# A change to a kernel

A Trainium2 kernel in raw Bass. Each change is traced through the code before it is run; then its result is given, and at the end why.

## The inputs

The reference program's inputs, by name, type and shape:

~~~text
L0_attn_hidden_states: float32 [2, 512, 256]
L0_attn_Wq: float32 [256, 2048]
L0_attn_Wk: float32 [256, 2048]
L0_attn_Wv: float32 [256, 2048]
L0_attn_Wo: float32 [2048, 256]
L0_attn_bo: float32 [256]
L0_ffn_router_w: float32 [256, 8]
L0_ffn_gate_w: float32 [8, 256, 256]
L0_ffn_up_w: float32 [8, 256, 256]
L0_ffn_down_w: float32 [8, 256, 256]
L0_ffn_shared_gate_w: float32 [256, 256]
L0_ffn_shared_up_w: float32 [256, 256]
L0_ffn_shared_down_w: float32 [256, 256]
L1_attn_Wqkv: float32 [256, 384]
L1_attn_bqkv: float32 [384]
L1_attn_Wo: float32 [256, 256]
L1_attn_bo: float32 [256]
L1_ffn_router_w: float32 [256, 8]
L1_ffn_gate_w: float32 [8, 256, 256]
L1_ffn_up_w: float32 [8, 256, 256]
L1_ffn_down_w: float32 [8, 256, 256]
L1_ffn_shared_gate_w: float32 [256, 256]
L1_ffn_shared_up_w: float32 [256, 256]
L1_ffn_shared_down_w: float32 [256, 256]
~~~

## The kernel

This version passes the check below. Parts that the changes do not touch are left out, as marked.

~~~python
from contextlib import ExitStack
import concourse.bass as bass
from concourse import mybir
F32 = mybir.dt.float32
F32R = mybir.dt.float32r
BF16 = mybir.dt.bfloat16
I32 = mybir.dt.int32
U32 = mybir.dt.uint32
ALU = mybir.AluOpType
ACT = mybir.ActivationFunctionType
AX = mybir.AxisListType
P = 128
B, S, D = 2, 512, 256
NT = B * S // P
TB = S // P
KC = D // P
EPS = 1e-5
INNER = 2048
SL = 512
NS = INNER // SL
CH = SL // P
HC = 64
E, F = 8, 256
FC = F // P
NR = NT + E - 1
NSF = 4
NU = NT + NR
def routed(u):
    return u - NSF if NSF <= u < NSF + NR else None
def shared_tile(u):
    return u if u < NSF else u - NR
NQ, NKV, HD = 32, 8, 8
GH = NQ // NKV
QKV = HD * (NQ + 2 * NKV)
KEND = HD * (NQ + NKV)
HW = 64
MAXAT = 6 * HD
VW = 32
NG = B * NKV
SCALE = float(1.0 / HD ** 0.5)
def build(nc, a, out, phases=4):
    ctx = ExitStack()
    with ctx:
        def sem(name):
            return ctx.enter_context(nc.semaphore(name))
        arena_at = [0]
        names = {}
        def at(name, shape, dt, where):
            n = 1
            for d in shape[1:]:
                n *= d
            size = n * (2 if dt == BF16 else 4)
            t = nc.alloc_sbuf_tensor_at(name, shape, dt, offset=where[0])
            where[0] += (size + 31) // 32 * 32
            assert where[0] <= LIMIT, (name, where[0], LIMIT, here[0])
            return t
        base = nc.sbuf_base
        LIMIT = nc.sbuf_usable_end
        fence = ctx.enter_context(nc.sbuf_tensor("arena", [P, (LIMIT - base - 256) // 4], F32))
# ... lines 60 to 92 left out
        xT_hi = at("xT_hi", [P, KC, B * S], F32R, in_xT)
        xT_lo = at("xT_lo", [P, KC, B * S], F32R, in_y)
        xn_hi = at("xn_hi", [P, NT, D], F32R, l0)
        xn_lo = at("xn_lo", [P, NT, D], F32R, l0)
        wk_f, wq_f, wv_f = (at(n, [P, KC, SL], F32, l0) for n in ("wk_f", "wq_f", "wv_f"))
        wo_f = at("wo_f", [P, CH, D], F32, l0)
        wk_hi, wk_lo, wq_hi, wq_lo = (at(n, [P, KC, SL], F32R, l0) for n in ("wk_hi", "wk_lo", "wq_hi", "wq_lo"))
        k_hi = [at(f"k_hi{b}", [P, TB, SL], F32R, l0) for b in range(B)]
        k_lo = [at(f"k_lo{b}", [P, TB, SL], F32R, l0) for b in range(B)]
# ... lines 102 to 171 left out
        psum = ctx.enter_context(nc.psum_tensor("psum", [P, 8 * 512], F32))
        ps = [psum[:, i * 512:(i + 1) * 512] for i in range(8)]
        sorted_x = [nc.dram_tensor(f"sorted_x{l}", [NR * P, D], F32).ap() for l in range(2)]
        sorted_y = [nc.dram_tensor(f"sorted_y{l}", [NR * P, D], F32).ap() for l in range(2)]
# ... lines 176 to 182 left out
        xn_ready, xT_made, xT_ready = sem("xn_ready"), sem("xT_made"), sem("xT_ready")
# ... lines 184 to 186 left out
        w_loaded = {n: sem(f"w_loaded_{n}") for n in ("k", "q", "v", "o")}
        w_hi_ready, w_lo_ready = ({n: sem(f"w_{p}_{n}") for n in "kq"} for p in ("hi", "lo"))
        split_hi, split_lo, xT_lo_ready = sem("split_hi"), sem("split_lo"), sem("xT_lo_ready")
        product = sem("product")
        act_done, dve_done = sem("act_done"), sem("dve_done")
        ksum_ready = sem("ksum_ready")
# ... lines 193 to 198 left out
        def trio(name):
            return [sem(f"{name}{l}") for l in range(2)]
# ... lines 201 to 222 left out
        def split_mm(o, lhs, rhs, start, stop, **kw):
            nc.tensor.matmul(o, lhs[0], rhs[0], start=start, stop=False, **kw)
            nc.tensor.matmul(o, lhs[0], rhs[1], start=False, stop=False, **kw)
            return nc.tensor.matmul(o, lhs[1], rhs[0], start=False, stop=stop, **kw)
        HEAD = [("Q", 0, j) for j in range(2, CH)] + [("G", 0, c) for c in range(KC)] + [("S", 0, 0)]
        HEAD += [("KV", 0, 0)] + [("G", 1, c) for c in range(KC)] + [("N", 0, 0)]
        HEAD += [("Q", 1, 0), ("Q", 1, 1), ("S", 1, 0), ("Q", 1, 2), ("Q", 1, 3), ("KV", 1, 0), ("N", 1, 0)]
        TAIL = [("BC", 0, 0), ("KVO", 0, 0), ("K+", 0, 0), ("BC", 0, 1), ("KVO", 0, 1), ("K+", 0, 1), ("BC", 0, 2),
# ... lines 231 to 234 left out
        STREAM = [(0, ("K", b, t)) for b in range(B) for t in range(TB)] + [(0, ("Q", 0, j)) for j in range(2)]
# ... lines 236 to 239 left out
        PRODUCTS = [x_ for x_ in STREAM if x_[1][0] != "OUT"]
        BY_ACT = [x_ for x_ in PRODUCTS if x_[1][0] in ("K", "G", "Q", "KVO")]
        BY_DVE = [x_ for x_ in PRODUCTS if x_[1][0] in ("K", "S", "KV", "N", "KVO", "BC")]
        BANKS = 4
        def made(s, n):
            return PRODUCTS.index((s, n)) + 1
        def act_through(s, n):
            return BY_ACT.index((s, n)) + 1
        def dve_through(s, n):
            return BY_DVE.index((s, n)) + 1
        def bank(s, n):
            return ps[PRODUCTS.index((s, n)) % BANKS]
        acc = [[ps[4 + 2 * b + i] for i in range(2)] for b in range(B)]
        NORMS = 8
        def load(eng, dst, src, s):
            return eng.dma_start(dst, src).then_inc(s, 16)
        def sync_program(sp):
            xv = a["L0_attn_hidden_states"].rearrange("b (t p) d -> p (b t) d", p=P)
            for half in range(2):
                load(sp, x[:, half * TB:(half + 1) * TB, :], xv[:, half * TB:(half + 1) * TB, :], x_loaded)
            cols = {n: a[f"L0_attn_W{n}"].rearrange("(c p) n -> p c n", p=P) for n in "kqv"}
            rows = a["L0_attn_Wo"].rearrange("(j p) n -> p j n", p=P)
            stage = {"k": wk_f, "q": wq_f, "v": wv_f, "o": wo_f}
            for s in range(NS):
                if s:
                    sp.wait_ge(w_hi_ready["k"], s)
                    sp.wait_ge(w_lo_ready["k"], s)
                load(sp, stage["k"][:], cols["k"][:, :, s * SL:(s + 1) * SL], w_loaded["k"])
                if s:
                    sp.wait_ge(w_hi_ready["q"], s)
                    sp.wait_ge(w_lo_ready["q"], s)
                load(sp, stage["q"][:], cols["q"][:, :, s * SL:(s + 1) * SL], w_loaded["q"])
                if s:
                    sp.wait_ge(product, made(s - 1, ("KV", 1, 0)))
                load(sp, stage["v"][:], cols["v"][:, :, s * SL:(s + 1) * SL], w_loaded["v"])
                if s:
                    sp.wait_ge(product, made(s - 1, ("KVO", 1, 1)))
                load(sp, stage["o"][:], rows[:, s * CH:(s + 1) * CH, :], w_loaded["o"])
                if s == 0:
                    small_loads(sp)
# ... lines 280 to 290 left out
        def small_loads(sp):
            for dst, name in ((bo0, "L0_attn_bo"), (bo1, "L1_attn_bo")):
                load(sp, dst[:], a[name].partition_broadcast(P), small_loaded)
            sp.wait_ge(consts, N_CONSTS)
            for l in range(2):
                load(sp, router[l][:, :, 0:E], a[f"L{l}_ffn_router_w"].rearrange("(c p) n -> p c n", p=P), small_loaded)
            for l in range(2):
                for i in range(NR):
                    load(sp, sorted_x[l][i * P:(i + 1) * P, :], zeros[:], zeroed)
        SMALL = 16 * 4
        def shared_loads(sp, l):
            pre = f"L{l}_ffn_"
            if l:
                sp.wait_ge(gu_made[0], NU)
                sp.wait_ge(d_made[0], NU)
            for i, n in enumerate(("gate", "up")):
                load(sp, shared_gu[:, :, i * F:(i + 1) * F], a[f"{pre}shared_{n}_w"].rearrange("(c p) f -> p c f", p=P),
                     shared_w[l])
            load(sp, shared_d[:], a[f"{pre}shared_down_w"].rearrange("(c p) f -> p c f", p=P), shared_w[l])
# ... lines 310 to 319 left out
            def fetch(r):
                if r >= 4:
                    sp.wait_ge(xgT_made[l], r - 3)
                load(sp, xg[r % 4][:], sorted_x[l][r * P:(r + 1) * P, :], xg_loaded[l][r % 4])
            for r in range(NR + 5):
                if r < NR:
                    fetch(r)
                if r >= 5:
                    o = r - 5
                    sp.wait_ge(yr_ready[l], NSF + o + 1)
                    load(sp, sorted_y[l][o * P:(o + 1) * P, :], yr[o % 4][:], yr_stored[l][o % 4])
        N_CONSTS = 13
        def gpsimd_program(pool):
            g = nc.gpsimd
            count = [0]
            def link(ins):
                count[0] += 1
                ins.then_inc(pool_chain, 1)
                pool.wait_ge(pool_chain, count[0])
            g.memset(zeros[:], 0.0).then_inc(consts, 1)
            g.memset(ones[:], 1.0).then_inc(consts, 1)
            g.memset(mhalf[:], -0.5).then_inc(consts, 1)
            link(g.memset(ident[:], 0.0))
            g.affine_select(out=ident[:], in_=ident[:], compare_op=ALU.not_equal, fill=1.0, base=0,
                            pattern=[[-1, P]], channel_multiplier=1).then_inc(consts, 1)
            for half in range(2):
                pool_rstd(pool, 0, 0, half)
            link(g.memset(below[:], 1.0))
            g.affine_select(out=below[:], in_=below[:], compare_op=ALU.is_gt, fill=0.0, base=0,
                            pattern=[[1, P]], channel_multiplier=-1).then_inc(consts, 1)
            link(g.memset(pick[:], 0.0))
            for t in range(TB):
                ins = g.affine_select(out=pick[:], in_=pick[:], compare_op=ALU.not_equal, fill=1.0, base=-32 * t,
                                      pattern=[[-2, CH], [-1, 2], [0, P // 2]], channel_multiplier=1)
                if t < TB - 1:
                    link(ins)
            ins.then_inc(consts, 1)
            link(g.memset(up_to[:], 1.0))
            g.affine_select(out=up_to[:], in_=up_to[:], compare_op=ALU.is_ge, fill=0.0, base=0,
                            pattern=[[1, E], [-1, E]], channel_multiplier=0).then_inc(consts, 1)
            kw = dict(channel_multiplier=0, allow_small_or_imprecise_dtypes=True)
            g.iota(rows_at[:], pattern=[[P, NT]], base=0, **kw).then_inc(consts, 1)
            g.iota(tile_no[:], pattern=[[1, 16]], base=0, **kw).then_inc(consts, 1)
            g.iota(rank_key[:], pattern=[[-1, E]], base=E, **kw).then_inc(consts, 1)
            g.memset(onesb[:], 1.0).then_inc(consts, 1)
            for l in range(2):
                g.memset(router[l][:], 0.0).then_inc(consts, 1)
            pool_l0(pool, link)
            for p in range(1, phases):
                norms = [(1, p - 1, 0), (1, p - 1, 1), (0, p, 0), (0, p, 1)]
                for of, block_, half in norms if p != 3 else [norms[i] for i in (0, 2, 1, 3)]:
                    pool_rstd(pool, of, block_, half)
                if p == 2:
                    pool_l1_loop(pool, link)
                if p != 2:
                    pool_moe(pool, p // 2)
            for half in range(2):
                pool_rstd(pool, 1, phases - 1, half)
        def pool_rstd(pool, of, p, half):
            sl = slice(half * TB, (half + 1) * TB)
            n = 2 * p + half
            pool.wait_ge(consts, 3)
            pool.wait_ge(var_ready[of], 2 * (n + 1))
            nc.gpsimd.tensor_tensor(rstd[of][:, sl], var[of][:, sl], mhalf[:, sl], ALU.pow).then_inc(rstd_ready[of], 1)
            pool.wait_ge(rstd_ready[of], 2 * n + 1)
            nc.gpsimd.tensor_tensor(shift[of][:, sl], nmean[of][:, sl], rstd[of][:, sl],
                                    ALU.mult).then_inc(rstd_ready[of], 1)
        def pool_l1(pool):
            g = nc.gpsimd
            g.memset(vals[:], 0.0).then_inc(l1_consts, 1)
            g.memset(ks[1][:].bitcast(F32), 0.0).then_inc(l1_consts, 1)
            for b in range(B):
                g.memset(qs[b][:, :, :, MAXAT:HW].bitcast(F32), 0.0).then_inc(l1_consts, 1)
            pool.wait_ge(l1_consts, 4)
            for ver in range(2):
                at_ = ver * HW + MAXAT
                g.memset(ks[1][:, :, :, ver, at_:at_ + 3], 1.0).then_inc(l1_consts, 1)
            g.memset(vals[:, :, :, HD:HD + 1], 1.0).then_inc(l1_consts, 1)
        def pool_l0(pool, link):
            g = nc.gpsimd
            stage = {"k": (wk_f, wk_hi, wk_lo), "q": (wq_f, wq_hi, wq_lo)}
            def weight_lo(n, s):
                full, hi, lo = stage[n]
                if s:
                    pool.wait_ge(product, made(s - 1, (n.upper(), 1, TB - 1)))
                pool.wait_ge(w_hi_ready[n], s + 1)
                g.tensor_tensor(lo[:], full[:], hi[:].bitcast(F32), ALU.subtract).then_inc(w_lo_ready[n], 1)
            weight_lo("k", 0)
            for half in range(2):
                sl = slice(half * TB, (half + 1) * TB)
                pool.wait_ge(split_hi, half + 1)
                g.tensor_tensor(xn_lo[:, sl], xn[:, sl], xn_hi[:, sl].bitcast(F32), ALU.subtract).then_inc(split_lo, 1)
            weight_lo("q", 0)
            for s in range(NS):
                for b in range(B):
                    pool.wait_ge(dve_done, dve_through(s, ("K", b, TB - 1)))
                    hi, lo = k_hi[b][:].bitcast(F32), k_lo[b][:].bitcast(F32)
                    if s or b:
                        pool.wait_ge(product, made(s, ("S", 0, 0)) if b else made(s - 1, ("S", 1, 0)))
                    link(g.tensor_tensor(ksum_t[:], hi[:, 0:2], hi[:, 2:4], ALU.add))
                    link(g.tensor_tensor(rest_of(lo)[0], lo[:, 0], lo[:, 1], ALU.add))
                    link(g.tensor_tensor(ksum_t[:, 1], ksum_t[:, 0], ksum_t[:, 1], ALU.add))
                    link(g.tensor_tensor(ksum_t[:, 0], lo[:, 2], lo[:, 3], ALU.add))
                    link(g.tensor_tensor(ksum_t[:, 0], ksum_t[:, 0], ksum[:], ALU.add))
                    g.tensor_tensor(ksum[:], ksum_t[:, 0], ksum_t[:, 1], ALU.add).then_inc(ksum_ready, 1)
                if s + 1 < NS:
                    weight_lo("k", s + 1)
                    weight_lo("q", s + 1)
        def rest_of(_):
            return [ksum[:]]
        def pool_moe(pool, l):
            g = nc.gpsimd
            pool.wait_ge(zeroed, 16 * 2 * NR)
            pool.wait_ge(slot_ready[l], 1)
            for t in range(NT):
                pool.wait_ge(scaled[l], t + 1)
                g.indirect_dma_start(sorted_x[l][:, :], bass.IndirectOffsetOnAxis(ap=slot[:, t:t + 1], axis=0),
                                     xn[:, t, :], None).then_inc(scattered[l], 16)
            if l == 0 and phases > 2:
                pool_l1(pool)
            for i in range(4):
                n = len([r for r in range(NR) if r % 4 == i])
                pool.wait_ge(yr_stored[l][i], 16 * n)
            for t in range(NT):
                g.indirect_dma_start(y[:, t, :], None, sorted_y[l][:, :],
                                     bass.IndirectOffsetOnAxis(ap=slot[:, t:t + 1], axis=0)).then_inc(gathered[l][t], 16)
        def vector_program(dve):
            v = nc.vector
            count = [0]
            def link(ins):
                count[0] += 1
                ins.then_inc(dve_chain, 1)
                dve.wait_ge(dve_chain, count[0])
            def mark(ins):
                count[0] += 1
                ins.then_inc(dve_chain, 1)
            def settle():
                dve.wait_ge(dve_chain, count[0])
# ... lines 458 to 462 left out
            def stats(src, half, make=None, y_before=0):
                of = int(src is y)
                tiles = range(half * TB, (half + 1) * TB)
                for t in tiles:
                    if make:
                        for n in ((t, t + 1) if t == tiles[0] else (t + 1,) if t < tiles[-1] else ()):
                            make(n)
                        dve.wait_ge(y_ready, y_before + t + 1)
                    mark(v.bn_stats(stat[:, t, :], src[:, t, :]))
                settle()
                for t in tiles:
                    mark(v.bn_aggr(mv[:, t, :], stat[:, t, :]))
                settle()
                sl = slice(half * TB, (half + 1) * TB)
                v.tensor_scalar(var[of][:, sl], mv[:, sl, 1], EPS, None, ALU.add).then_inc(var_ready[of], 1)
                v.tensor_scalar(nmean[of][:, sl], mv[:, sl, 0], -1.0, None, ALU.mult).then_inc(var_ready[of], 1)
            def close_y(p, half, make_y):
                stats(y, half, make_y, p * NT)
# ... lines 481 to 488 left out
                        ins.then_inc(last_summed, 1)
                    else:
                        mark(ins)
                if p < phases - 1:
                    settle()
                    stats(x, half)
            def residual(p, make_y):
                if p == 2:
                    close_y(p, 1, make_y)
                    close_x(p, 1)
                else:
                    for half in range(2):
                        close_y(p, half, make_y)
                    for half in range(2):
                        close_x(p, half)
            def turn_lo(i):
                dve.wait_ge(xT_ready, i + 1)
                cols = slice(i * 256, (i + 1) * 256)
                v.tensor_tensor(xT_lo[:, :, cols], ps[i][:].rearrange("p (c n) -> p c n", c=KC),
                                xT_hi[:, :, cols].bitcast(F32), ALU.subtract).then_inc(xT_lo_ready, 1)
            for half in range(2):
                dve.wait_ge(x_loaded, 32)
                stats(x, half)
            for half in range(2):
                dve.wait_ge(xn_ready, (half + 1) * TB)
                sl = slice(half * TB, (half + 1) * TB)
                v.tensor_copy(xn_hi[:, sl], xn[:, sl]).then_inc(split_hi, 1)
            for i in range(4):
                turn_lo(i)
            dve.wait_ge(consts, N_CONSTS)
            v.tensor_copy(pick_r[:], pick[:]).then_inc(const_casts, 1)
            dve.wait_ge(split_lo, 2)
            for b in range(B):
                for zero in (nk[b], rec_hi[b], rec_lo[b]):
                    v.memset(zero[:].bitcast(F32), 0.0).then_inc(const_casts, 1)
            dve.wait_ge(const_casts, 12)
            dve_l0(dve, link, mark, settle)
            dve.wait_ge(small_loaded, SMALL)
            def l0_y(t):
                dve.wait_ge(out_done, t // TB + 1)
                v.tensor_tensor(y[:, t, :], acc[t // TB][t % TB // 2][:, t % 2 * D:(t % 2 + 1) * D], bo0[:],
                                ALU.add).then_inc(y_ready, 1)
            residual(0, l0_y)
            for p in range(1, phases):
                make_y = dve_l1(dve, link, mark, settle, close_y, close_x) if p == 2 else dve_moe(dve, link, p // 2)
                residual(p, make_y)
        def dve_l0(dve, link, mark, settle):
            v = nc.vector
            def q_low(s, b, j):
                dve.wait_ge(q_hi_ready, (s * B + b) * CH + j + 1)
                v.tensor_tensor(q_lo[b][:, j], q[b][:, j], q_hi[b][:, j].bitcast(F32), ALU.subtract).then_inc(q_lo_ready, 1)
            for s, n in BY_DVE:
                kind, b, i = n
# ... lines 542 to 544 left out
                else:
                    dve.wait_ge(product, made(s, n))
                if kind == "K":
                    if s:
                        dve.wait_ge(ksum_ready, (s - 1) * B + b + 1)
                    ins = v.scalar_tensor_tensor(k_lo[b][:, i], pt[:], 0.0, k_hi[b][:, i].bitcast(F32),
                                                 ALU.max, ALU.subtract)
                elif kind == "S":
                    ins = v.tensor_tensor(nk[b][:].rearrange("p (j m) -> p j m", j=CH)[:, :, 0:2], pt[:].rearrange("p (j m) -> p j m", j=CH)[:, :, 0:2],
# ... lines 554 to 557 left out
                elif kind == "N":
# ... lines 559 to 561 left out
                    for t in range(TB):
                        rows, cols = slice(t * 32, (t + 1) * 32), slice(t * P, (t + 1) * P)
                        mark(v.tensor_copy(rec_hi[b][rows, cols], rec[rows, :]))
                    settle()
                    for t in range(TB):
                        rows, cols = slice(t * 32, (t + 1) * 32), slice(t * P, (t + 1) * P)
                        v.tensor_tensor(rec_lo[b][rows, cols], rec[rows, :], rec_hi[b][rows, cols].bitcast(F32),
                                        ALU.subtract).then_inc(rec_ready, 1)
                    continue
                elif kind == "KVO":
                    ins = v.tensor_tensor(kvo_lo[b][:, 2 * i:2 * i + 2], pt[:].rearrange("p (j m) -> p j m", j=2),
                                          kvo_hi[b][:, 2 * i:2 * i + 2].bitcast(F32), ALU.subtract)
                else:
                    ins = v.tensor_tensor(q[b][:, i], q[b][:, i], pt[:], ALU.mult)
# ... lines 576 to 581 left out
        def dve_moe(dve, link, l):
# ... lines 583 to 606 left out
            link(v.tensor_reduce(tiles_end[:], cmp[:], AX.X, ALU.add))
            link(v.tensor_tensor(row0[:], tiles_end[:], tiles_of[:], ALU.subtract))
            link(v.tensor_scalar(row0[:], row0[:], float(P), None, ALU.mult))
            link(v.tensor_tensor(place[:], place[:], row0[:].unsqueeze(1).to_broadcast([P, NT, E]), ALU.add))
# ... lines 611 to 621 left out
            for i in range(NU + 2):
# ... lines 623 to 627 left out
                if i >= 2:
                    u = i - 2
                    dve.wait_ge(d_made[l], u + 1)
                    r = routed(u)
                    if r is not None and r >= 4:
                        dve.wait_ge(yr_stored[l][r % 4], 16 * (r // 4))
                    dst = y_shared[:, shared_tile(u), :] if r is None else yr[r % 4][:]
                    v.tensor_copy(dst, ps[6 + u % 2][:, 0:D]).then_inc(yr_ready[l], 1)
            dve.wait_ge(yr_ready[l], NU)
            def moe_y(t):
                dve.wait_ge(gathered[l][t], 16)
                v.tensor_tensor(y[:, t, :], y[:, t, :], y_shared[:, t, :], ALU.add).then_inc(y_ready, 1)
            return moe_y
        def scalar_program(act):
            def turn(p, i):
                act.wait_ge(xT_made, 4 * p + i + 1)
                cols = slice(i * 256, (i + 1) * 256)
                dst = xT_hi if p == 0 else xT
                nc.scalar.activation(dst[:, :, cols], ps[i][:].rearrange("p (c n) -> p c n", c=KC),
                                     ACT.Copy).then_inc(xT_ready, 1)
            def weight_hi(n, s):
                full, hi = {"k": (wk_f, wk_hi), "q": (wq_f, wq_hi)}[n]
                if s:
                    act.wait_ge(product, made(s - 1, (n.upper(), 1, TB - 1)))
                    act.wait_ge(w_lo_ready[n], s)
                act.wait_ge(w_loaded[n], 16 * (s + 1))
                nc.scalar.activation(hi[:], full[:], ACT.Copy).then_inc(w_hi_ready[n], 1)
            def normalise(p):
                for half in range(2):
                    act.wait_ge(rstd_ready[0], 2 * (2 * p + half + 1))
                    for t in range(half * TB, (half + 1) * TB):
                        nc.scalar.activation(xn[:, t, :], x[:, t, :], ACT.Identity, bias=shift[0][:, t:t + 1],
                                             scale=rstd[0][:, t:t + 1]).then_inc(xn_ready, 1)
                    if p:
                        turn(p, 2 * half)
                        turn(p, 2 * half + 1)
            def complete(p):
                for t in range(NT):
                    if p == phases - 1:
                        act.wait_ge(last_summed, t + 1)
                        act.wait_ge(rstd_ready[1], 2 * (2 * p + t // TB + 1))
                    nc.scalar.activation(x[:, t, :], x[:, t, :], ACT.Identity,
                                         bias=shift[1][:, t:t + 1]).then_inc(x_summed, 1)
            normalise(0)
            weight_hi("k", 0)
            weight_hi("q", 0)
            for i in range(4):
                turn(0, i)
            for s, n in PRODUCTS:
                kind, b, i = n
                pt = bank(s, n)
                if (s, n) in BY_ACT:
                    act.wait_ge(product, made(s, n))
                    if kind == "K":
                        if s:
                            act.wait_ge(ksum_ready, (s - 1) * B + b + 1)
                        nc.scalar.activation(k_hi[b][:, i], pt[:], ACT.Relu).then_inc(act_done, 1)
                    elif kind == "G":
                        nc.scalar.activation(kx[:, i], pt[:], ACT.Copy).then_inc(act_done, 1)
                    elif kind == "Q":
                        if s:
                            act.wait_ge(q_lo_ready, ((s - 1) * B + b) * CH + i + 1)
                        nc.scalar.activation(q[b][:, i], pt[:], ACT.Relu).then_inc(act_done, 1)
                    else:
                        nc.scalar.activation(kvo_hi[b][:, 2 * i:2 * i + 2],
                                             pt[:].rearrange("p (j m) -> p j m", j=2), ACT.Copy).then_inc(act_done, 1)
                elif kind == "BC":
                    act.wait_ge(dve_done, dve_through(s, n))
                    nc.scalar.activation(q_hi[b][:, i], q[b][:, i], ACT.Copy).then_inc(q_hi_ready, 1)
                if s + 1 < NS and n == ("K", 1, TB - 1):
                    weight_hi("k", s + 1)
                if s + 1 < NS and n == ("Q", 1, CH - 1):
                    weight_hi("q", s + 1)
            for p in range(1, phases):
                normalise(p)
# ... lines 703 to 705 left out
                else:
                    act_moe(act, p // 2)
                if p == 1 and phases > 2:
                    act.wait_ge(gu_made[0], NU)
                    nc.scalar.activation(ks0[:].bitcast(F32).rearrange("p t g v n -> p (t g v n)").rearrange(
# ... lines 711 to 732 left out
                    nc.scalar.activation(hT[u % 2][:], ps[4 + u % 2][:, 0:F].rearrange("p (c n) -> p c n", c=FC),
                                         ACT.Copy).then_inc(hT_ready[l], 1)
                r = i + 2 - NSF
                if 0 <= r < NR:
                    act.wait_ge(xgT_made[l], r + 1)
                    if r >= 2:
                        act.wait_ge(gu_made[l], i + 1)
                    nc.scalar.activation(xgT[r % 2][:], ps[r % 2][:, 0:D].rearrange("p (c n) -> p c n", c=KC),
                                         ACT.Copy).then_inc(xgT_ready[l], 1)
        def tensor_program(pe):
            mm = nc.tensor.matmul
            def turn_x(p):
                if p == 0:
                    pe.wait_ge(consts, 4)
                for i in range(4):
                    for t in (2 * i, 2 * i + 1):
                        pe.wait_ge(xn_ready, NT * p + t + 1)
                        for c in range(KC):
                            last = nc.tensor.transpose(ps[i][:, c * 256 + t % 2 * P:c * 256 + (t % 2 + 1) * P],
                                                       xn[:, t, c * P:(c + 1) * P], ident[:])
                    last.then_inc(xT_made, 1)
            turn_x(0)
            pe.wait_ge(xT_lo_ready, 4)
            pe_l0(pe)
            for p in range(1, phases):
                turn_x(p)
                if p == 2:
                    pe_l1(pe)
                else:
                    pe_moe(pe, p // 2)
        def pe_l0(pe):
            mm = nc.tensor.matmul
            def out_mm(s, b, t, j):
                o = acc[b][t // 2][:, t % 2 * D:(t % 2 + 1) * D]
                tok = slice(t * P, (t + 1) * P)
                return split_mm(o, (q_hi[b][:, j, tok], q_lo[b][:, j, tok]), (kvo_hi[b][:, j], kvo_lo[b][:, j]),
                                start=(s == 0 and j == 0 and t % 2 == 0), stop=(s == NS - 1 and j == CH - 1),
                                skip_group_check=True)
            for s, n in STREAM:
                kind, b, i = n
                if kind == "OUT":
# ... lines 774 to 779 left out
                    else:
                        if i == 0:
                            pe.wait_ge(dve_done, dve_through(s, ("KVO", 1, 1)))
                        pe.wait_ge(q_lo_ready, (s * B + 1) * CH + i + 1)
                        for t in range(TB):
                            last = out_mm(s, 1, t, i)
                    if s == NS - 1 and i == TB - 1:
                        last.then_inc(out_done, 1)
                    continue
                pos = PRODUCTS.index((s, n))
                if pos >= BANKS:
                    before = PRODUCTS[pos - BANKS]
                    if before in BY_DVE:
                        pe.wait_ge(dve_done, dve_through(*before))
                    else:
                        pe.wait_ge(act_done, act_through(*before))
                pt = bank(s, n)
                if kind == "K":
                    if (b, i) == (0, 0):
                        pe.wait_ge(w_lo_ready["k"], s + 1)
                    tok = slice((b * TB + i) * P, (b * TB + i + 1) * P)
                    for c in range(KC):
                        last = split_mm(pt[:], (xT_hi[:, c, tok], xT_lo[:, c, tok]), (wk_hi[:, c], wk_lo[:, c]),
                                        c == 0, c == KC - 1)
                elif kind == "Q":
                    if (b, i) == (0, 0):
                        pe.wait_ge(w_lo_ready["q"], s + 1)
                    ch, tok = slice(i * P, (i + 1) * P), slice(b * S, (b + 1) * S)
                    for c in range(KC):
                        last = split_mm(pt[:], (wq_hi[:, c, ch], wq_lo[:, c, ch]), (xT_hi[:, c, tok], xT_lo[:, c, tok]),
                                        c == 0, c == KC - 1)
                elif kind == "G":
                    if s == 0:
                        pe.wait_ge(split_lo, b + 1)
                    ch = slice(i * P, (i + 1) * P)
                    for t in range(TB):
                        pe.wait_ge(dve_done, dve_through(s, ("K", b, t)))
                        last = split_mm(pt[:], (xn_hi[:, b * TB + t, ch], xn_lo[:, b * TB + t, ch]),
                                        (k_hi[b][:, t], k_lo[b][:, t]), t == 0, t == TB - 1)
# ... lines 819 to 842 left out
                else:
                    pe.wait_ge(rec_ready, (s * B + b + 1) * TB)
                    mm(pt[:], pick_r[:, i], rec_hi[b][:], start=True, stop=False)
                    last = mm(pt[:], pick_r[:, i], rec_lo[b][:], start=False, stop=True)
                last.then_inc(product, 1)
        def pe_moe(pe, l):
            mm = nc.tensor.matmul
            if l == 0:
                pe.wait_ge(small_loaded, SMALL)
# ... lines 852 to 859 left out
            for i in range(2):
                last = nc.tensor.transpose(ps[6][:, (2 + i) * P:(3 + i) * P], lgT[:, i * P:(i + 1) * P], ident[:])
            last.then_inc(logits_made[l], 1)
            def ranks():
                pe.wait_ge(hot_ready[l], 1)
                for t in range(NT):
                    o = ps[7][:, t * E:(t + 1) * E]
                    for j in range(t):
                        mm(o, onesb[:], hot[:, j], start=(j == 0), stop=False)
                    mm(o, below[:], hot[:, t], start=(t == 0), stop=True)
                for j in range(NT):
                    last = mm(ps[7][:, NT * E:(NT + 1) * E], onesb[:], hot[:, j], start=(j == 0), stop=(j == NT - 1))
                last.then_inc(rank_made[l], 1)
# ... lines 873 to 891 left out
            def turn_h(u):
                pe.wait_ge(h_ready[l], u + 1)
                if u >= 2:
                    pe.wait_ge(hT_ready[l], u - 1)
                for c in range(FC):
                    last = nc.tensor.transpose(ps[4 + u % 2][:, c * P:(c + 1) * P], h[u % 2][:, c * P:(c + 1) * P], ident[:])
                last.then_inc(hT_made[l], 1)
            def turn_rows(r):
                pe.wait_ge(xg_loaded[l][r % 4], 16 * (r // 4 + 1))
                if r >= 2:
                    pe.wait_ge(xgT_ready[l], r - 1)
                for c in range(KC):
                    last = nc.tensor.transpose(ps[r % 2][:, c * P:(c + 1) * P], xg[r % 4][:, c * P:(c + 1) * P], ident[:])
                last.then_inc(xgT_made[l], 1)
            def down(u):
# ... lines 907 to 935 left out
        STEPS = NG * TB
        LAG = 7
        PROJ_AT = STEPS + 1
        PROJ_BANK = [ps[2 + t % 2] for t in range(TB)] + ps[TB:NT]
        QKV_BANK = (4, 5, 6, 0, 1, 2, 3, 4)
        K1_AT = (7, 11, 15, 19, 23, 27, 31, 35)
        def turns_at(c):
# ... lines 943 to 945 left out
            if c in K1_AT:
                items.append(("k", 1, K1_AT.index(c)))
            if c % TB == 0 and c // TB + 1 < NG:
                items.append(("q1", 0, c // TB + 1))
            if c % TB == 1 and 0 <= (c - 5) // TB < NG:
                items.append(("q2", 0, (c - 5) // TB))
            if c % TB == 2 and 0 <= (c - 14) // TB < NG:
                items.append(("o", 0, (c - 14) // TB))
            return items
        END = STEPS + 12
        FIRST = [("k", 0, t) for t in range(TB)] + [("q1", 0, 0)]
        TURNS = FIRST + [x_ for c_ in range(END) for x_ in turns_at(c_)]
        BY_READER = {"act": [x_ for x_ in TURNS if x_[0] != "o"], "dve": [x_ for x_ in TURNS if x_[0] == "o"]}
        def turn_no(what):
            return TURNS.index(what) + 1
        def turn_bank(n):
            return ps[(7, 5, 6, 7, 5)[n] if n < len(FIRST) else 7]
        LAST_IN_BANK = {3: 0, 4: 1, 5: 3}
        def wait_read(eng, what):
            if what[0] == "o":
                eng.wait_ge(att_ready, BY_READER["dve"].index(what) + 1)
            else:
                eng.wait_ge(turn_copied, BY_READER["act"].index(what) + 1)
        def act_l1(act):
            def copy_turn(what):
                kind, b, i = what
                act.wait_ge(turned, turn_no(what))
                turned_ = turn_bank(TURNS.index(what)).bitcast(BF16)
                if kind == "k":
                    half, t = i // TB, i % TB
                    dst, src = kT[b][:, half * 4:half * 4 + 4, :, t * P:(t + 1) * P], turned_.rearrange(
                        "p (g w n) -> p g w n", g=4, w=2)
                else:
                    dst, src = (qT1 if kind == "q1" else qT2)[i % 2][:], turned_.rearrange("p (i n) -> p i n", i=2)
                nc.scalar.activation(dst, src, ACT.Copy).then_inc(turn_copied, 1)
            def query_stack(hh, i):
                act.wait_ge(part_ready, 3 * hh + i + 1)
                for t in range(TB):
                    stack_queries(nc.scalar, 0, t, i, HALVES[hh]).then_inc(q_stacked[0], 1)
# ... lines 985 to 989 left out
            for c in range(END):
                d = c - LAG
                if c < 6 and c % 2 == 1:
                    query_stack(1, c // 2)
                if 0 <= d < STEPS:
# ... lines 995 to 1008 left out
        HALVES = (slice(0, NQ // 2), slice(NQ // 2, NQ))
        QUERY_AT = ((0, 3), (3, 2), (5, 1))
        def stack_queries(eng, b, t, i, heads=slice(0, NQ)):
            at_, n = QUERY_AT[i]
            nh = heads.stop - heads.start
            dst = qs[b][:, t, heads, at_ * HD:(at_ + n) * HD].rearrange("p h (n d) -> p h n d", d=HD)
            src = part[b][i][:, t, heads.start * HD:heads.stop * HD].rearrange(
                "p (h d) -> p h d", d=HD).unsqueeze(2).to_broadcast([P, nh, n, HD])
            if eng is nc.scalar:
                return eng.activation(dst, src, ACT.Copy)
            return eng.tensor_copy(dst, src)
        def stack_keys(eng, b, ver, at_, i):
            return eng.tensor_copy(ks[b][:, :, :, ver, ver * HW + at_ * HD:ver * HW + (at_ + 1) * HD],
                                   part[b][i][:, :, NQ * HD:].rearrange("p t (g d) -> p t g d", d=HD))
        KEY_PARTS = (0, 1, 2, 0, 1, 0)
        def pool_l1_loop(pool, link):
            g = nc.gpsimd
            b = 1
            def split(k, tiles, cols):
                i = k // 2
                src = qkv[:, b * TB + tiles.start:b * TB + tiles.stop, cols] if i == 0 else rest[b][i - 1][:, tiles, cols]
                if k % 2 == 0:
                    link(g.tensor_copy(part[b][i][:, tiles, cols], src))
                else:
                    link(g.tensor_tensor(rest[b][i][:, tiles, cols], src, part[b][i][:, tiles, cols], ALU.subtract))
            work = [lambda k=k: split(k, slice(0, TB), slice(NQ * HD, KEND)) for k in range(5)]
            work += [lambda ver=ver, at_=at_, i=i: stack_keys(g, b, ver, at_, i).then_inc(k_stacked[b], 1)
# ... lines 1036 to 1040 left out
            assert sum(shares) == len(work)
            pool.wait_ge(qkv_ready, NT)
            for n in range(NG):
                first = sum(shares[:n])
                for step in work[first:first + (shares[n] if n < len(shares) else 0)]:
                    step()
                bb, gg = n // NKV, n % NKV
                pool.wait_ge(max_read, (n + 1) * TB * 2)
                to = [qs[bb][:, :, gg * GH:(gg + 1) * GH, MAXAT + i] for i in range(3)]
                m = mx[n % 2]
                link(g.tensor_copy(to[0], m[:]))
                link(g.tensor_tensor(mr[0][:], m[:], to[0], ALU.subtract))
                link(g.tensor_copy(to[1], mr[0][:]))
                link(g.tensor_tensor(mr[1][:], mr[0][:], to[1], ALU.subtract))
                g.tensor_copy(to[2], mr[1][:]).then_inc(max_ready, 1)
        def pe_l1(pe):
            mm = nc.tensor.matmul
            pe.wait_ge(l1_loaded, 48)
            for t in range(NT):
# ... lines 1060 to 1065 left out
                last.then_inc(qkv_made, 1)
            def turn(what):
                n = TURNS.index(what)
                if n >= 3:
                    wait_read(pe, TURNS[LAST_IN_BANK.get(n, n - 1)])
                into = turn_bank(n)
                kind, b, i = what
                if kind == "o":
                    pe.wait_ge(oT_ready, i + 1)
                    for t in range(TB):
                        last = nc.tensor.transpose(into[:, t * P:(t + 1) * P], oT[:, t * P:(t + 1) * P], ident[:])
                elif kind == "k":
                    pe.wait_ge(k_stacked[b], 2 * len(KEY_PARTS))
                    half, t = i // TB, i % TB
                    for k in range(8):
                        last = nc.tensor.transpose(into.bitcast(BF16)[:, k * P:(k + 1) * P],
                                                   ks[b][:, t, half * 4 + k // 2, k % 2, :], identb[:])
                else:
                    b, g = i // NKV, i % NKV
                    pe.wait_ge(q_stacked[b], 3 * TB * (2 if b == 0 and g >= NKV // 2 else 1))
                    if kind == "q2":
                        pe.wait_ge(max_ready, i + 1)
                    for k in range(2):
                        for t in range(TB):
                            last = nc.tensor.transpose(
                                into.bitcast(BF16)[:, (k * TB + t) * P:(k * TB + t + 1) * P],
                                qs[b][:, t, GH * g + 2 * k:GH * g + 2 * k + 2, :].rearrange("p h w -> p (h w)"), identb[:])
                last.then_inc(turned, 1)
            def scores1(c, i):
                n, t = c // TB, c % TB
                b, g = n // NKV, n % NKV
                if 2 * c + i >= 2:
                    pe.wait_ge(max_read, 2 * c + i - 1)
                if t == 0 and i == 0:
                    wait_read(pe, ("q1", 0, n))
                    if g in (0, NKV // 2):
# ... lines 1102 to 1106 left out
            def scores2(d, i):
                n, kc = d // TB, d % TB
                b, g = n // NKV, n % NKV
                if kc == 0 and i == 0:
                    wait_read(pe, ("q2", 0, n))
                for ver in range(2):
                    k = d * GH + 2 * i + ver
                    if k >= 2:
                        pe.wait_ge(exp_ready, k - 1)
                    mm(ps[4 + ver], kT[b][:, g, ver, kc * P:(kc + 1) * P], qT2[n % 2][:, i, :], start=True,
                       stop=True).then_inc(s2_made, 1)
            def weigh(d):
                n, kc = d // TB, d % TB
                b, g = n // NKV, n % NKV
                pe.wait_ge(exp_ready, (d + 1) * GH)
                if kc == 0 and n:
                    pe.wait_ge(oT_ready, n)
                for j in range(GH):
                    last = mm(ps[6][j * VW:(j + 1) * VW, :], vals[:, b * TB + kc, g, :], pr[d % 3][:, j],
                              start=(kc == 0), stop=(kc == TB - 1), skip_group_check=True)
                last.then_inc(av_done, 1)
# ... lines 1128 to 1140 left out
            def project(t):
                if t < TB:
                    pe.wait_ge(att0_copied, t + 1)
                    if t >= 2:
                        pe.wait_ge(y_ready, 2 * NT + t - 1)
                else:
                    pe.wait_ge(att1_copied, t - TB + 1)
                for c in range(KC):
                    last = mm(PROJ_BANK[t][:, 0:D], xT[:, c, t * P:(t + 1) * P], wo1[:, c],
                              start=(c == 0), stop=(c == KC - 1))
                last.then_inc(proj_made, 1)
# ... lines 1152 to 1178 left out
        def dve_l1(dve, link, mark, settle, close_y, close_x):
            v = nc.vector
            dve.wait_ge(l1_loaded, 48)
            def take(t):
                dve.wait_ge(qkv_made, t + 1)
                v.tensor_tensor(qkv[:, t, :], ps[QKV_BANK[t]][:, 0:QKV], bqkv[:], ALU.add).then_inc(qkv_ready, 1)
# ... lines 1185 to 1199 left out
            def query_step(hh, k):
                i, cols = k // 2, slice(HALVES[hh].start * HD, HALVES[hh].stop * HD)
                src = qkv[:, 0:TB, cols] if i == 0 else rest[0][i - 1][:, :, cols]
                if k % 2 == 0:
                    v.tensor_copy(part[0][i][:, :, cols], src).then_inc(part_ready, 1)
                    dve.wait_ge(part_ready, 3 * hh + i + 1)
                else:
                    link(v.tensor_tensor(rest[0][i][:, :, cols], src, part[0][i][:, :, cols], ALU.subtract))
# ... lines 1208 to 1214 left out
            def maximum(c, i):
                n, t = c // TB, c % TB
                dve.wait_ge(s1_made, 2 * c + i + 1)
                if t == 0 and n >= 2:
                    dve.wait_ge(max_ready, n - 1)
                v.tensor_reduce(mx[n % 2][:, t, 2 * i:2 * i + 2], psum[:, i * 1024:(i + 1) * 1024].rearrange(
                    "p (h n) -> p h n", h=2), AX.X, ALU.max, negate=True).then_inc(max_read, 1)
# ... lines 1222 to 1234 left out
            def l1_y(t):
                dve.wait_ge(proj_made, t + 1)
                v.tensor_tensor(y[:, t, :], PROJ_BANK[t][:, 0:D], bo1[:], ALU.add).then_inc(y_ready, 1)
            def copy_att(t):
                dve.wait_ge(attT_made, t + 1)
                v.tensor_copy(xT[:, :, t * P:(t + 1) * P],
                              ps[t % 2][:, 0:D].rearrange("p (c n) -> p c n", c=KC)).then_inc(att0_copied, 1)
# ... lines 1242 to 1263 left out
        def _(eng):
            sync_program(eng)
        @block.gpsimd
        def _(eng):
            gpsimd_program(eng)
        @block.vector
        def _(eng):
            vector_program(eng)
        @block.scalar
        def _(eng):
            scalar_program(eng)
        @block.tensor
        def _(eng):
            tensor_program(eng)
_INS = ['L0_attn_hidden_states', 'L0_attn_Wq', 'L0_attn_Wk', 'L0_attn_Wv', 'L0_attn_Wo', 'L0_attn_bo',
# ... lines 1279 to 1282 left out
def kernel(**inputs):
# ... lines 1284 to 1288 left out
    for name in _INS:
        arr = np.ascontiguousarray(inputs[name])
        arrays[f"in_{name}"] = arr
        args[name] = nc.dram_tensor(f"in_{name}", arr.shape, mybir.dt.from_np(arr.dtype), kind="ExternalInput").ap()
    out = nc.dram_tensor("out_x", (B, S, D), F32, kind="ExternalOutput").ap()
# ... lines 1294 to 1297 left out
~~~

## The check

Each version is built for the chip and then run in the instruction-level simulator with its race detector on. The run must end, and the outputs must be finite and agree with the reference within bounds. A version can fail by a data race, a semaphore race, a deadlock, NaN or inf, wrong values, a read of memory that it has not written, or a refusal by the build. The simulator fills memory that was never written with NaN and refuses most reads of bytes that still belong to an earlier tile.

## Change 1, to the kernel above

~~~diff
--- before.py
+++ after.py
@@ -336,6 +336,12 @@
                 count[0] += 1
                 ins.then_inc(pool_chain, 1)
                 pool.wait_ge(pool_chain, count[0])
+            def weight_lo(n, s):
+                full, hi, lo = {"k": (wk_f, wk_hi, wk_lo), "q": (wq_f, wq_hi, wq_lo)}[n]
+                if s:
+                    pool.wait_ge(product, made(s - 1, (n.upper(), 1, TB - 1)))
+                pool.wait_ge(w_hi_ready[n], s + 1)
+                g.tensor_tensor(lo[:], full[:], hi[:].bitcast(F32), ALU.subtract).then_inc(w_lo_ready[n], 1)
             g.memset(zeros[:], 0.0).then_inc(consts, 1)
             g.memset(ones[:], 1.0).then_inc(consts, 1)
             g.memset(mhalf[:], -0.5).then_inc(consts, 1)
@@ -344,6 +350,7 @@
                             pattern=[[-1, P]], channel_multiplier=1).then_inc(consts, 1)
             for half in range(2):
                 pool_rstd(pool, 0, 0, half)
+            weight_lo("k", 0)
             link(g.memset(below[:], 1.0))
             g.affine_select(out=below[:], in_=below[:], compare_op=ALU.is_gt, fill=0.0, base=0,
                             pattern=[[1, P]], channel_multiplier=-1).then_inc(consts, 1)
@@ -364,7 +371,7 @@
             g.memset(onesb[:], 1.0).then_inc(consts, 1)
             for l in range(2):
                 g.memset(router[l][:], 0.0).then_inc(consts, 1)
-            pool_l0(pool, link)
+            pool_l0(pool, link, weight_lo)
             for p in range(1, phases):
                 norms = [(1, p - 1, 0), (1, p - 1, 1), (0, p, 0), (0, p, 1)]
                 for of, block_, half in norms if p != 3 else [norms[i] for i in (0, 2, 1, 3)]:
@@ -395,16 +402,8 @@
                 at_ = ver * HW + MAXAT
                 g.memset(ks[1][:, :, :, ver, at_:at_ + 3], 1.0).then_inc(l1_consts, 1)
             g.memset(vals[:, :, :, HD:HD + 1], 1.0).then_inc(l1_consts, 1)
-        def pool_l0(pool, link):
+        def pool_l0(pool, link, weight_lo):
             g = nc.gpsimd
-            stage = {"k": (wk_f, wk_hi, wk_lo), "q": (wq_f, wq_hi, wq_lo)}
-            def weight_lo(n, s):
-                full, hi, lo = stage[n]
-                if s:
-                    pool.wait_ge(product, made(s - 1, (n.upper(), 1, TB - 1)))
-                pool.wait_ge(w_hi_ready[n], s + 1)
-                g.tensor_tensor(lo[:], full[:], hi[:].bitcast(F32), ALU.subtract).then_inc(w_lo_ready[n], 1)
-            weight_lo("k", 0)
             for half in range(2):
                 sl = slice(half * TB, (half + 1) * TB)
                 pool.wait_ge(split_hi, half + 1)
@@ -509,12 +508,12 @@
             for half in range(2):
                 dve.wait_ge(x_loaded, 32)
                 stats(x, half)
+            for i in range(4):
+                turn_lo(i)
             for half in range(2):
                 dve.wait_ge(xn_ready, (half + 1) * TB)
                 sl = slice(half * TB, (half + 1) * TB)
                 v.tensor_copy(xn_hi[:, sl], xn[:, sl]).then_inc(split_hi, 1)
-            for i in range(4):
-                turn_lo(i)
             dve.wait_ge(consts, N_CONSTS)
             v.tensor_copy(pick_r[:], pick[:]).then_inc(const_casts, 1)
             dve.wait_ge(split_lo, 2)
@@ -654,13 +653,14 @@
                 nc.scalar.activation(hi[:], full[:], ACT.Copy).then_inc(w_hi_ready[n], 1)
             def normalise(p):
                 for half in range(2):
+                    if p == 0 and half == 1:
+                        weight_hi("k", 0)
                     act.wait_ge(rstd_ready[0], 2 * (2 * p + half + 1))
                     for t in range(half * TB, (half + 1) * TB):
                         nc.scalar.activation(xn[:, t, :], x[:, t, :], ACT.Identity, bias=shift[0][:, t:t + 1],
                                              scale=rstd[0][:, t:t + 1]).then_inc(xn_ready, 1)
-                    if p:
-                        turn(p, 2 * half)
-                        turn(p, 2 * half + 1)
+                    turn(p, 2 * half)
+                    turn(p, 2 * half + 1)
             def complete(p):
                 for t in range(NT):
                     if p == phases - 1:
@@ -669,10 +669,7 @@
                     nc.scalar.activation(x[:, t, :], x[:, t, :], ACT.Identity,
                                          bias=shift[1][:, t:t + 1]).then_inc(x_summed, 1)
             normalise(0)
-            weight_hi("k", 0)
             weight_hi("q", 0)
-            for i in range(4):
-                turn(0, i)
             for s, n in PRODUCTS:
                 kind, b, i = n
                 pt = bank(s, n)
@@ -752,7 +749,6 @@
                                                        xn[:, t, c * P:(c + 1) * P], ident[:])
                     last.then_inc(xT_made, 1)
             turn_x(0)
-            pe.wait_ge(xT_lo_ready, 4)
             pe_l0(pe)
             for p in range(1, phases):
                 turn_x(p)
@@ -797,6 +793,8 @@
                 if kind == "K":
                     if (b, i) == (0, 0):
                         pe.wait_ge(w_lo_ready["k"], s + 1)
+                    if s == 0:
+                        pe.wait_ge(xT_lo_ready, (b * TB + i) // 2 + 1)
                     tok = slice((b * TB + i) * P, (b * TB + i + 1) * P)
                     for c in range(KC):
                         last = split_mm(pt[:], (xT_hi[:, c, tok], xT_lo[:, c, tok]), (wk_hi[:, c], wk_lo[:, c]),
~~~

### Trace

1. Hunks in order.
 - Pool, `gpsimd_program`: `weight_lo` is now defined here. It touches `wk_f`/`wk_hi`/`wk_lo`, the q trio, `w_hi_ready` and `w_lo_ready`.
 - Pool: `weight_lo("k", 0)` is called after the two `pool_rstd` calls and before `below`.
 - Pool: `pool_l0` takes `weight_lo` as a parameter, and its own definition and first k call go.
 - DVE: the four `turn_lo(i)` move ahead of the two `xn_hi` copies. They touch `ps[0..3]`, `xT_hi`, `xT_lo`, `xT_ready`, `xT_lo_ready`, `xn_ready` and `split_hi`.
 - ACT, `normalise`: for p == 0, `weight_hi("k", 0)` goes between the halves, and `turn(p, 2*half)` and `turn(p, 2*half+1)` run for every p.
 - ACT: the later `weight_hi("k", 0)` and four `turn(0, i)` go.
 - PE: `pe.wait_ge(xT_lo_ready, 4)` before `pe_l0` goes.
 - PE: for `K` at s == 0 there is now `pe.wait_ge(xT_lo_ready, (b * TB + i) // 2 + 1)`.

2. Pool: is `weight_lo` usable at its new place? `g` and `link` exist in `gpsimd_program`. `made` is not evaluated for s = 0. The subtract has SBUF operands only, which is legal for Pool. It waits `w_hi_ready["k"]` >= 1, raised by the ACT copy of `wk_f`, which itself waits `w_loaded["k"]` >= 16. The writer of `wk_hi` and, transitively, the load of `wk_f` are ordered. The later calls inside `pool_l0` use the passed function, and k at s = 0 is issued exactly once. This place closes.

3. Is there a cycle in the head?
 - Pool raises `consts` to 4 (zeros, ones, mhalf, ident), then runs `pool_rstd` for halves 0 and 1. These wait `var_ready[0]` >= 2 and 4, supplied by the DVE `stats`, which wait `x_loaded` >= 32.
 - ACT half 0 waits `rstd_ready[0]` >= 2 and raises `xn_ready` to 4. `turn(0,0)` then waits `xT_made` >= 1, and `turn(0,1)` waits 2.
 - PE waits `consts` >= 4 and `xn_ready` 1..4 and raises `xT_made` to 2. So ACT proceeds.
 - ACT `weight_hi("k", 0)` waits only the load. Half 1 waits `rstd_ready[0]` >= 4, which Pool raises before it blocks in `weight_lo`. `xn_ready` reaches 8 and `xT_made` 4.
 - DVE `turn_lo(0..3)` waits `xT_ready` 1..4, all raised by ACT without any `split_hi`. Then `split_hi` reaches 2, Pool finishes its constants and raises `split_lo`, and DVE gets `consts` at 13.
 No link points back, so no deadlock is found.

4. DVE order: do the `xn_hi` copies lose a wait by coming later? They still wait `xn_ready` 4 and 8. The consumers still wait: Pool on `split_hi`, and PE `G` at s == 0 on `split_lo` >= b + 1, where the Pool subtract follows the DVE copy. This closes at `pe.wait_ge(split_lo, b + 1)`.

5. PE operands of the first K products. For (b,i) = (0,0), `tok` is columns 0..127 and the wait value is 0//2+1 = 1. `turn_lo(0)` wrote columns 0..255 of `xT_lo` after `xT_ready` >= 1, so both operands exist. For (0,1) the wait is 1, columns 128..255, covered. For (0,2) and (0,3) the wait is 2, columns 256..511, covered. For (1,3) the wait is 7//2+1 = 4, columns 896..1023, covered. The new wait is exact for the SBUF reads.

6. The removed wait also guarded something else: the banks. `turn_x(0)` puts transposes for i = 0..3 into `ps[i]`, two token tiles per bank. ACT `turn(0,i)` and DVE `turn_lo(i)` both read `ps[i]`. The products take `bank(s, n)` = `ps[PRODUCTS.index % 4]`, and `STREAM` starts with K (0,0), (0,1), (0,2), (0,3), so these land in `ps[0]`, `ps[1]`, `ps[2]`, `ps[3]`. Product t therefore overwrites a bank whose contents are token tiles 2t and 2t+1, while its wait is t//2+1. Are the readers of the bank finished?
 - t = 0: `ps[0]`, wait 1, `turn_lo(0)` done, and ACT `turn(0,0)` done through `xT_ready` >= 1. Ordered.
 - t = 1: `ps[1]`, wait 1. `turn_lo(1)` needs count 2. Not covered.
 - t = 2: `ps[2]`, wait 2. `turn_lo(2)` needs 3. Not covered.
 - t = 3: `ps[3]`, wait 2. `turn_lo(3)` needs 4. Not covered.

7. Does another wait order them? The bank guard `if pos >= BANKS` is skipped for positions 0..3. The first K also waits `w_lo_ready["k"]` >= 1. That follows the ACT `weight_hi("k", 0)`, which now sits after `turn(0,0)` and `turn(0,1)` and before `turn(0,2)`. So it can cover at most ACT's reads of `ps[0]` and `ps[1]`. On the Pool side it follows `pool_rstd` half 1, whose DVE source is `stats`, issued before every `turn_lo`. Nothing in that chain includes `turn_lo(1)`, `turn_lo(2)` or `turn_lo(3)`, nor ACT's `turn(0,2)` and `turn(0,3)`. `xT_lo_ready` >= 2 implies `xT_ready` >= 2, which likewise says nothing of `turn(0,2)`.

8. Could the PE queue itself help? PE orders its own transposes before its matmuls, but not the ACT or DVE reads of those results. K (0,2) begins with `start` true into `ps[2]` on all 128 partitions, while DVE is to read all 512 columns of `ps[2]` in `turn_lo(2)`. The Trainium skill's PSUM page says a TensorE write and a VectorE or ScalarE read of one bank and quadrant at once are a collision, and the hardware does not arbitrate them. So this is a write after read with no order, and a bank conflict when they meet.

9. Later positions: K (1,0) at position 4 waits `dve_done` through K (0,0). That DVE work comes after every `turn_lo` on the DVE queue, so its bank is free. The trouble is limited to positions 1 to 3. The left-out part of `dve_l0` does not affect it, because PE reaches those matmuls without waiting for `dve_done`.

10. Semaphores: `xT_lo_ready` is raised only by DVE, in order, and `w_hi_ready["k"]` only by ACT. Totals are unchanged, and no increment has a competitor.

11. Weighing: the missing bank order for K (0,1), (0,2) and (0,3) against `turn_lo(1..3)` holds on every schedule as an absent edge, early in the run. If late weights delay the PE, the bytes may survive, but the accesses stay unordered. Wrong `xT_hi` or `xT_lo` values would be a consequence met later. The forecast is a data race on PSUM banks 1 to 3, reported by the race detector.

Verdict before the run: it fails with a data race (chance of passing: 4 in 100).

### Result

The version failed with a data race.

~~~text
PsumBankConflict: PSUM bank conflict (core 0): PE WRITE(psum) and the earlier DVE READ(psum) both use PSUM bank 1, partitions 0-31, and nothing orders them: the earlier instruction is DVE instruction #27 and engine PE is only synchronized with DVE instructions through #26.
Prior Instruction I-1110 : DVE TensorTensor wait:S[xT_ready]>=2 out=[dt.float32r@xT_lo_83_set+256:[[2048, 128], [1024, 2], [1, 256]]] in=[dt.float32@psum_set+512:[[4096, 128], [1, 512]], dt.float32@xT_hi_82_set+256:[[2048, 128], [1024, 2], [1, 256]]] op=AluOpType.subtract  update:S[xT_lo_ready]++1
Current Instruction I-4261 :  PE Matmult wait:S[xT_lo_ready]>=1 out=[dt.float32@psum_set+512:[[4096, 128], [1, 512]]] in=[dt.float32r@wk_hi_90_set:[[1024, 128], [1, 512]], dt.float32r@xT_hi_82_set+128:[[2048, 128], [1, 128]]] start_tensor_calc=True stop_tensor_calc=False tile_size=(128, 128) tile_position=(0, 0) 
~~~

## Trying a fix

Step 6 found it: K (0,1) writes bank 1 after `xT_lo_ready` >= 1, while `turn_lo(1)`, DVE instruction #27, still reads offset 512. Positions 2 and 3 slip alike. The K wait must cover the bank's reader, count i + 1 for batch 0, as well as the operand columns.

~~~diff
--- before.py
+++ after.py
@@ -795,5 +795,5 @@
                         pe.wait_ge(w_lo_ready["k"], s + 1)
                     if s == 0:
-                        pe.wait_ge(xT_lo_ready, (b * TB + i) // 2 + 1)
+                        pe.wait_ge(xT_lo_ready, min(b * TB + i + 1, 4))
                     tok = slice((b * TB + i) * P, (b * TB + i + 1) * P)
                     for c in range(KC):
~~~

K (0,i) now waits for `turn_lo(i)`, which itself waited for ACT's `turn(0,i)`, so both readers of bank i are finished. Batch 1 waits for 4, which covers all columns. The four increments depend on PE only through `turn_x(0)`, issued earlier, so no cycle arises. The cap keeps the count reachable. The remaining risk is a second fault from the moved work in left-out lines, and it looks small. Chance of passing: 90 in 100.

The patched version passed the check.

The run confirms that the bank waits remove the reported conflict and show no other fault; the patched version was not run on a chip. The patch cures the fault. It gives up some overlap: K (0,2) and K (0,3) now wait for second-half tokens that they do not read. Another place to mend is the bank choice: block 0's transposes and both readers could likely use `ps[4 + i]`, first needed by `acc`. It rests partly on the left-out lines of `OUT`.

## Why change 1 failed

The PSUM page of the Trainium skill decides it: different engines on one bank and quadrant need an order, even when the SBUF operands are ready. It measures wrong reads and `PSUM_COLLISION` when they meet, so a chip is exposed too; whether they meet in time was not run. Before the change, `pe.wait_ge(xT_lo_ready, 4)` put DVE's four reads, and through `xT_ready` ACT's four, before any product.

The trace in hindsight. The forecast was right, by the true cause. Step 6 decided it, and step 7 closed the other route, since `w_lo_ready["k"]` covers no `turn_lo`. The failing run settles `ps[1]` against DVE only. The conflicts on `ps[2]` and `ps[3]`, and those of ACT's `turn(0,2)` and `turn(0,3)` with K (0,2) and K (0,3), follow from the code but were not reported by a run. The patched version orders them all: `turn_lo(i)` raises the count to i + 1 only after it has waited for ACT's `turn(0,i)`.

To carry over. When one wait for a whole phase is split into waits per operand, check each new count also against the PSUM bank the instruction overwrites, especially for the first uses of a bank rotation that carry no guard.
